# A change to a kernel

A Trainium2 kernel in raw Bass. Each change is traced through the code before it is run; then its result is given, and at the end why.

## The inputs

The reference program's inputs, by name, type and shape:

~~~text
L0_attn_x: float32 [4, 256, 256]
L0_attn_Wq: float32 [256, 256]
L0_attn_bq: float32 [256]
L0_attn_Wk: float32 [256, 256]
L0_attn_bk: float32 [256]
L0_attn_Wv: float32 [256, 256]
L0_attn_bv: float32 [256]
L0_attn_Wo: float32 [256, 256]
L0_attn_bo: float32 [256]
L0_ffn_router_weight: float32 [64, 256]
L0_ffn_gate_up_proj: float32 [64, 256, 192]
L0_ffn_down_proj: float32 [64, 96, 256]
L0_c: float32 [4, 256]
L0_wmod: float32 [256, 1536]
~~~

## The kernel

This version passes the check below. Parts that the changes do not touch are left out, as marked.

~~~python
import concourse.bass as bass
from concourse import mybir
from contextlib import ExitStack
def adaln_moe_program(nc, x, wqkvT, bias, woT, routerT, gate_up, down, cond, wmod,
                      rope, consts, token_ids, out):
    FP32, BF16, FP16 = mybir.dt.float32, mybir.dt.bfloat16, mybir.dt.float16
    I32, U32 = mybir.dt.int32, mybir.dt.uint32
    ACT, ALU, AX = mybir.ActivationFunctionType, mybir.AluOpType, mybir.AxisListType
    B, S, H = x.shape
    P = 128
    TPB = S // P
    HC = H // P
    NH = 16
    D = H // NH
    E, _, GU = gate_up.shape
    I = GU // 2
    K = 8
    CAP = 128
    TOK = B * S
    SLOTS = E * CAP
    ROW = H + 4
    NACC = 4
    ACCROWS = TOK + CAP
# ... lines 24 to 28 left out
    FAR = -3.0e38
    BIGSLOT = 2 * SLOTS
    slot_rows = nc.dram_tensor("slot_rows", [SLOTS, ROW], FP32, kind="Internal").ap()
    sums = [nc.dram_tensor(f"sum{a}", [ACCROWS, H], FP32, kind="Internal").ap() for a in range(NACC)]
    mod_dram = nc.dram_tensor("mod_rows", [B, 2 * H], FP32, kind="Internal").ap()
    ctx = ExitStack()
    with ctx:
        def sb(name, shape, dt=FP32):
            return ctx.enter_context(nc.sbuf_tensor(name, shape, dt))
        def sem(name):
            return ctx.enter_context(nc.semaphore(name))
# ... lines 40 to 42 left out
        rows = sb("rows", [P, TPB, ROW])
        cst = sb("cst", [P, 4 * P + NH + E])
        ident = cst[:, 0:P]
        tok = sb("tok", [P, B * TPB + 1], I32)
# ... lines 47 to 49 left out
        NXE = 8
# ... lines 51 to 68 left out
        xe = ffn([NXE, ROW])
        xeT = ffn([2, HC * CAP])
# ... lines 71 to 73 left out
        hidT = ffn([2, CAP], parts=I)
        gatew = ffn([NXE])
        meta = ffn([NXE, 4])
        ye = ffn([NACC, H])
        SC = TPB * S - P
        scratch = region(arena, EARLY * EW, E * EW)
        probT = scratch([2, 4 * SC])
        v_aug = scratch([TPB, NH, 32])
        qT = scratch([NH // 2, S], FP16)
# ... lines 83 to 86 left out
        q_split = scratch([TPB, NH, 4, D], FP16)
        k_split = scratch([TPB, NH, 4, D], FP16)
# ... lines 89 to 98 left out
        before = region(arena, EARLY * EW, EARLY * EW + 2 * 4 * SC)
        wmod_sb = before([HC, 6 * H])
        at = EARLY * EW + 2 * 4 * SC + TPB * NH * 32
        before = region(arena, at, at + NH * S // 4)
        bias_p = before([3, P], BF16, parts=4 * H // P)
        at += NH * S // 4 + HC * S + TPB * H + (TPB + 1) * 2 * H + TPB * NH * 4 * D
        before = region(arena, at, at + 8 * H)
        bias_f = before([2, P], parts=4 * H // P)
# ... lines 107 to 114 stand in the diff
        maskTb = early([P], BF16)
        prefixb = early([P], BF16)
        onesb = sb("onesb", [P, P], BF16)[:, :]
        pickb = early([NH, P], BF16)
        ones3 = early([P], BF16, parts=3)
        bias3 = early([4 * H], BF16, parts=3)
# ... lines 121 to 130 left out
        rmax = sb("rmax", [P, TPB, NH])
        negr = early([TPB, NH])
        neg2 = early([TPB, P // NH, NH], BF16)
        negT = early([S], BF16)
        rden = sb("rden", [P, TPB, NH])
        logit = early([TPB, E])
        logit_rep = early([TPB, E])
        top8 = sb("top8", [P, TPB, K])
        exp8 = sb("exp8", [P, TPB, K])
        sum8 = sb("sum8", [P, TPB])
        sel = early([TPB, E], BF16)
        seen = early([TPB + 1, E], BF16)
        code = early([2, TPB, E])
        code8 = sb("code8", [P, TPB, K])
        slot_idx = sb("slot_idx", [P, TPB, K], U32)
        bank = [ctx.enter_context(nc.psum_tensor(f"bank{i}", [P, 512], FP32)) for i in range(8)]
        bank16 = [b[:, :].bitcast(FP16) for b in bank]
        bankb = [b[:, :].bitcast(BF16) for b in bank]
# ... lines 149 to 194 left out
        p_s1 = sem("scores_for_max")
        v_max = sem("max_taken")
# ... lines 197 to 199 left out
        p_s2 = sem("scoresT_in_bank")
# ... lines 201 to 207 left out
        p_o = sem("o_proj_done")
        v_x2 = sem("x2_variance")
        a_rs2 = sem("rstd2_guess")
        v_nm = sem("rstd2_and_mean_ready")
        a_xn2 = sem("xn2_ready")
        p_rows = sem("h2_rows_in_bank")
        a_rows = sem("h2_rows_ready")
        p_h2T = sem("h2T_in_bank")
        a_h2T = sem("h2T_ready")
        p_log = sem("logits_in_bank")
        v_top = sem("top8_ready")
        a_sum = sem("sum8_ready")
# ... lines 220 to 222 left out
        v_rank = sem("ranks_bank_free")
        v_slot = sem("slots_ready")
        g_sent = sem("rows_moved")
        g_free = sem("rows_free")
        g_scat = sem("rows_scattered")
# ... lines 228 to 240 left out
        added = [sem(f"added{a}") for a in range(NACC)]
        sum_ld = [[sem(f"sums_loaded{a}_{b}") for b in range(B)] for a in range(NACC)]
# ... lines 243 to 245 left out
        part = arena[:, 0:NACC * B * TPB * H].rearrange("p (a b t h) -> p a b t h", a=NACC, b=B, t=TPB)
        def sum_of(e):
            return e % NACC
        def adds_before(e, a):
            return sum(1 for n in range(e) if sum_of(n) == a)
        ALL = range(TPB)
        chunks = [(g, 0, 4, 0) for g in range(4)] + [(g, i0, 2, 1) for g in range(4) for i0 in (0, 2)]
        def back_bank(what, alt):
# ... lines 254 to 259 stand in the diff
                    .broadcast_to([P, NH, 2, D]))
        block = ctx.enter_context(nc.Block())
        def linker(eng, chain):
            n = [0]
            def link(ins):
                n[0] += 1
                ins.then_inc(chain, 1)
                eng.wait_ge(chain, n[0])
            def clear():
                eng.sem_clear(chain)
# ... lines 270 to 272 left out
        def _(sp):
# ... lines 274 to 278 left out
            sp.dma_start(bias_f[:, 0, :], bias).then_inc(s_bias, 16)
            sp.dma_start(cst[:, :], consts).then_inc(s_c, 16)
            sp.dma_start(wqkv_sb, wqkvT.rearrange("(k p) n -> p k n", p=P)).then_inc(s_w, 16)
            sp.dma_start(rope_sb[:, :, :, :], rope.rearrange("(t p) a d -> p t a d", p=P)).then_inc(s_rt, 16)
            sp.dma_start(tok[:, :], token_ids).then_inc(s_rt, 16)
# ... lines 284 to 291 left out
            def load_experts(e0, n, s):
                some = bass.ds(e0, n)
# ... lines 294 to 299 left out
            def fill_slots(n):
                sp.dma_start(slot_rows[n * 1024:(n + 1) * 1024, :].rearrange("(e c) r -> c e r", c=CAP),
                             zero_row[:, None, :].broadcast_to([P, 8, ROW])).then_inc(s_fill, 16)
# ... lines 303 to 307 left out
            sp.dma_start(gaB, mod_dram[None, :, H:2 * H].broadcast_to([P, B, H])).then_inc(s_mb, 16)
            sp.dma_start(gbB[:, :, :], mod_dram[None, :, 0:H].broadcast_to([P, B, H])).then_inc(s_mb, 16)
            for n in range(2, 8):
                fill_slots(n)
            for a in range(NACC):
                sp.dma_start(sums[a].rearrange("(n p) h -> p n h", p=P),
                             zero_row[:, None, 0:H].broadcast_to([P, ACCROWS // P, H])).then_inc(s_fill, 16)
            for e0 in range(0, EARLY, GRP):
                load_experts(e0, GRP, s_ew)
            sp.wait_ge(v_slot, B * TPB)
            load_experts(EARLY, GRP, s_lw[0])
            sp.wait_ge(g_scat, 16 * K * B * TPB)
            def load_slots(i, j, first):
# ... lines 321 to 324 left out
                sp.dma_start(xe[:, j, :], slot_rows.rearrange("(e c) r -> c e r", c=CAP)[:, e, :]).then_inc(xe_ld[j], 16)
# ... lines 326 to 335 left out
            with sp.Fori(6, E // GRP) as i:
                load_eight(i, None, None, None)
            for a in range(NACC):
                sp.wait_ge(added[a], 16 * adds_before(E, a))
                for b in range(B):
                    sp.dma_start(part[:, a, b, :, :],
                                 sums[a][b * S:(b + 1) * S, :].rearrange("(t p) h -> p t h", p=P)
                                 ).then_inc(sum_ld[a][b], 16)
            for b in range(B):
                sp.wait_ge(v_out, b + 1)
                sp.dma_start(out[b].rearrange("(t p) h -> p t h", p=P), x_sb[:, bass.ts(b, TPB), :]).then_inc(s_out, 16)
            sp.wait_ge(s_out, 16 * B)
        @block.gpsimd
        def _(pool):
# ... lines 350 to 354 left out
            link(nc.gpsimd.tensor_copy(bias_p[:, 1, :], bias_f[:, 1, :]))
            link(nc.gpsimd.tensor_tensor(bias_f[:, 0, :], bias_f[:, 1, :], bias_p[:, 1, :], ALU.subtract))
            nc.gpsimd.tensor_copy(bias_p[:, 2, :], bias_f[:, 0, :]).then_inc(g_bias, 1)
            link(nc.gpsimd.memset(zero_row[:, :], 0.0))
# ... lines 359 to 368 stand in the diff
            nc.gpsimd.tensor_copy(ident16, ident)
            nc.gpsimd.memset(v_aug, 0.0).then_inc(g_zv, 1)
            pool.wait_ge(g_zv, 1)
            nc.gpsimd.memset(v_aug[:, :, :, D:D + 1], 1.0)
            nc.gpsimd.tensor_copy(identb, ident)
            nc.gpsimd.tensor_copy(maskb, cst[:, P:2 * P]).then_inc(g_csts, 1)
            nc.gpsimd.tensor_copy(maskTb, cst[:, 2 * P:3 * P])
            nc.gpsimd.tensor_copy(prefixb, cst[:, 3 * P:4 * P])
            nc.gpsimd.tensor_copy(pickb[:, :, :], cst[:, 4 * P:4 * P + NH, None].broadcast_to([P, NH, P])).then_inc(g_csts, 1)
# ... lines 378 to 384 left out
            pool.wait_ge(s_fill, 16 * (8 + NACC))
            def beside_last_attention(n):
# ... lines 387 to 389 left out
                elif n in (2, 3, 4, 5, 6, 7):
                    pool.wait_ge(p_s2, 12 * c + 2 * n - 3)
                elif n in (8, 9):
                    pool.wait_ge(p_pv, 4 * c + n - 5)
                elif n == 10:
                    pool.wait_ge(p_attq, TPB * B)
                elif n == 11:
                    pool.wait_ge(p_attT, B)
                elif n == 12:
                    pool.wait_ge(p_o, B)
                elif n == 13:
                    pool.wait_ge(v_x2, B)
                elif n == 14:
                    pool.wait_ge(v_nm, B)
                elif n == 15:
                    pool.wait_ge(p_h2T, B)
# ... lines 406 to 435 stand in the diff
                    pool.wait_ge(v_sel, it)
# ... lines 437 to 452 stand in the diff
                    pool.wait_ge(v_slot, TPB * b + t + 1)
                    for k in range(K):
                        if b < B - 2:
                            beside(b, K * t + k)
                        elif b == B - 2:
                            beside_last_attention(K * t + k)
# ... lines 459 to 479 stand in the diff
        def _(act):
            link, clear = linker(act, ach)
            act.wait_ge(s_ct, 16)
            nc.scalar.activation(condT[:, 1, :, :], condT[:, 0, :, :], ACT.Tanh, scale=0.5).then_inc(a_tanh, 1)
            nc.scalar.preload_act_table_set("natural_log_exp_and_others")
            def rstd_guess(rs):
                link(nc.scalar.activation(rs[:, 1, :], rs[:, 0, :], ACT.Ln))
                return nc.scalar.activation(rs[:, 2, :], rs[:, 1, :], ACT.Exp, scale=-0.5)
# ... lines 488 to 490 left out
            def front(it):
                act.wait_ge(p_xnT, it + 1)
                for k in range(HC):
                    nc.scalar.activation(h1T[:, k, :], bank[3][:, k * S:(k + 1) * S], ACT.Identity,
                                         bias=modT[:, k, bass.ts(it, 1)], scale=modT[:, 2 + k, bass.ts(it, 1)]).then_inc(a_h1T, 1)
            def high(it, t):
                act.wait_ge(v_rope, TPB * it + t + 1)
                nc.scalar.activation(q_split[:, t, :, 0:2, :], rope_part(t, 0), ACT.Copy).then_inc(a_hi, 1)
                nc.scalar.activation(k_split[:, t, :, 0::2, :], rope_part(t, 1), ACT.Copy).then_inc(a_hi, 1)
            def softmax(b, it):
                n = 0
                for g in range(4):
                    if g >= 2:
                        act.wait_ge(p_pv, 4 * b + g - 1)
                    for part in range(3):
                        act.wait_ge(p_s2, 12 * b + n + 1)
                        dst = probT[:, g % 2, part * 512:(part + 1) * 512]
                        nc.scalar.activation(dst, bank[4 + n % 3][:, :], ACT.Exp, scale=SCALE).then_inc(a_exp, 1)
# ... lines 509 to 511 left out
                    if g >= 2:
                        half = g - 2
                        act.wait_ge(p_pv, 4 * b + 2 * half + 2)
                        nc.scalar.activation(att_sb[:, half, :], bank[7][:, :], ACT.Copy).then_inc(a_att, 1)
            def v_copy(it):
                act.wait_ge(p_v, TPB * (it + 1))
                nc.scalar.activation(v_aug[:, :, :, 0:D], bank[3][:, :].rearrange("p (t h d) -> p t h d", t=TPB, h=NH),
                                     ACT.Copy).then_inc(a_vaug, 1)
            def k_copy(it, t):
                act.wait_ge(p_qkT, 4 * it + 2 * t + 2)
                src = bank16[(0, 3)[t]].rearrange("p (g q) -> p g q", q=P)
                for half in range(2):
                    r = slice(64 * half, 64 * half + 64)
                    nc.scalar.activation(kz[r, half::2, t * P:(t + 1) * P], src[r, :, :], ACT.Copy).then_inc(a_kT, 1)
            def att_copy(ts, n, alt):
                act.wait_ge(p_attT, n)
                q = slice(ts[0] * P, (ts[-1] + 1) * P)
                nc.scalar.activation(attT[:, :, q], back_bank("attT", alt)[:, :].rearrange("p (k q) -> p k q", k=HC)[:, :, q],
                                     ACT.Copy).then_inc(a_attT, 1)
            def rstd(ts, n):
                act.wait_ge(v_x2, n)
                rstd_guess(rs2[:, :, tiles(ts)]).then_inc(a_rs2, 1)
            def h2_normalise(b, ts, n):
                act.wait_ge(v_nm, n)
                for t in ts:
                    nc.scalar.activation(r2[:, t, :], x_sb[:, TPB * b + t, :], ACT.Identity, bias=rs2[:, 1, t:t + 1],
                                         scale=rs2[:, 3, t:t + 1]).then_inc(a_xn2, 1)
            def h2_copy(b, ts, n, alt):
                act.wait_ge(p_h2T, n)
                q = slice(ts[0] * P, (ts[-1] + 1) * P)
                for k in range(HC):
                    src = back_bank("h2T", alt)[:, k * S:(k + 1) * S]
                    nc.scalar.activation(h2T[:, k, q], src[:, q], ACT.Identity, bias=modT2[:, k, bass.ds(b, 1)],
# ... lines 545 to 557 stand in the diff
                nc.scalar.activation(negT, bankb[0][:, 0:S], ACT.Copy).then_inc(a_negT, 1)
            def statistics(n0, n1):
                for n in range(n0, n1):
                    link(nc.scalar.activation(dump[:, n % TPB, :], x_sb[:, n, :], ACT.Identity, scale=1.0 / H,
                                              accum_out=mv1[:, n, 0:1]))
                link(nc.scalar.activation(neg_mean[:, n0:n1], mv1[:, n0:n1, 0], ACT.Copy, scale=-1.0 / float(H) ** 0.5))
                for n in range(n0, n1):
                    last = nc.scalar.activation(dump[:, n % TPB, :], x_sb[:, n, :], ACT.Square, scale=1.0 / float(H) ** 0.5,
                                                bias=neg_mean[:, n:n + 1], accum_out=mv1[:, n, 1:2])
# ... lines 567 to 583 left out
            nc.scalar.activation(mod_rows[:, :], bank[7][0:B * 2 * HC, P:2 * P], ACT.Copy).then_inc(a_mod, 1)
# ... lines 585 to 587 left out
            def one_round(it, more):
# ... lines 589 to 591 left out
                att_copy(ALL, it, 0)
                k_copy(it, 1)
                if more:
                    front(it + 1)
                rstd(ALL, it)
# ... lines 597 to 603 stand in the diff
                one_round(it, True)
            clear()
            one_round(B - 1, False)
            softmax(B - 1, None)
            for t in ALL:
                att_copy((t,), B + t, t)
            rstd((0,), B)
            h2_normalise(B - 1, (0,), B)
            h2_copy(B - 1, (0,), B, 0)
# ... lines 613 to 622 stand in the diff
                if not last:
                    act.wait_ge(p_xeT, s + 1)
                    if not (first and j < 2):
                        act.wait_ge(p_gu, s - 1)
                    nc.scalar.activation(xeT[:, j % 2, :], bank[j % 2][:, 0:HC * CAP], ACT.Copy).then_inc(a_xeT, 1)
                if not (first and j < 1) and not (last and j > 0):
# ... lines 629 to 633 left out
                    nc.scalar.activation(tanhg[:, q % 2, :], bank[2 + q % 2][:, 0:I], ACT.Tanh, scale=0.5).then_inc(a_tg, 1)
                    if not first:
                        act.wait_ge(v_ye, s - GRP + (j == 0))
                    nc.scalar.activation(gatew[:, q:q + 1], bank[2 + q % 2][:, GU:GU + 1], ACT.Exp,
                                         bias=meta[:, q, 0:1]).then_inc(a_w, 1)
                if not (first and j < 2) and not (last and j > 1):
# ... lines 640 to 643 left out
                    nc.scalar.activation(hidT[:, q % 2, :], bank[4 + q % 2][0:I, 0:CAP], ACT.Copy).then_inc(a_hidT, 1)
            for j in range(GRP):
                expert_steps(0, j, True, False)
            with act.Fori(1, E // GRP) as i:
                for j in range(GRP):
                    expert_steps(i, j, False, False)
            for j in range(3):
                expert_steps(E // GRP, j, False, True)
        @block.tensor
        def _(pe):
            mm = nc.tensor.matmul
            def keep_warm(n, idle=bank[0]):
                for _ in range(n):
                    mm(idle[:, :], onesb, onesb[:, None, :].broadcast_to([P, 4, P]), start=True, stop=True)
            pe.wait_ge(v_ones, 1)
            keep_warm(10)
# ... lines 660 to 688 left out
            def qkv(it, t, what=(0, 1)):
                pe.wait_ge(a_h1T, HC * (it + 1))
                for n in what:
                    dst, c0, c1 = ((bank[1 + t][:, :], 0, 2 * H), (bank[3][:, t * H:(t + 1) * H], 2 * H, 3 * H))[n]
                    for k in range(HC):
                        mm(dst, h1T[:, k, t * P:(t + 1) * P], wqkv_sb[:, k, c0:c1], start=k == 0, stop=False)
                    if isinstance(it, int) and it == 0 and t == 0:
                        pe.wait_ge(s_b3, 48)
                    mm(dst, ones3, bias3[:, c0:c1], start=False, stop=True).then_inc((p_qkv, p_v)[n], 1)
# ... lines 698 to 706 left out
            def scores_for_max(it, n0, n1, b):
                for n in range(n0, n1):
                    g, i0, nh, qt = chunks[n]
                    if n in (0, 4):
                        pe.wait_ge(v_qT, TPB * it + qt + 1)
                        pe.wait_ge(a_kT, 2 * (TPB * it + qt + 1))
                    heads = groups[g][i0:i0 + nh]
                    bk = bank[4 + n % 3]
                    if n >= 3:
                        pe.wait_ge(v_max, 12 * it + n - 2)
                    w = (qt + 1) * P
                    view = bk[:, 0:len(heads) * w].rearrange("p (h k) -> p h k", k=w)
                    mm(view[:, :, w - P:w], identb, maskb[:, None, :].broadcast_to([P, len(heads), P]),
                       start=True, stop=False, skip_group_check=True)
                    for i, h in enumerate(heads):
                        last = mm(view[:, i, :], qT[:, h // 2, qt * P:(qt + 1) * P], kz[:, h, 0:w],
                                  start=False, stop=i == len(heads) - 1, skip_group_check=True)
                    last.then_inc(p_s1, 1)
            def neg_transposes(it):
                pe.wait_ge(v_neg, it + 1)
                if not isinstance(it, int) or it > 0:
                    pe.wait_ge(a_rows, it)
# ... lines 729 to 732 left out
            def attend(b):
                pe.wait_ge(a_negT, b + 1)
                n = 0
                def pv(g):
                    if g == 0:
                        pe.wait_ge(v_rank, b + 1)
# ... lines 739 to 741 left out
                    for kt in range(TPB):
                        for i, h in enumerate(groups[g]):
                            c = (g % 2) * S
                            src = (probT[:, g % 2, i * S:(i + 1) * S] if kt == 0 else
# ... lines 746 to 749 left out
                for g in range(4):
                    for heads, kt in ((groups[g][0:2], 0), (groups[g][2:4], 0), (groups[g], 1)):
# ... lines 752 to 763 left out
                        last.then_inc(p_s2, 1)
# ... lines 765 to 782 left out
            def o_proj(ts, n, alt):
                pe.wait_ge(a_attT, n)
                for t in ts:
                    dst = back_bank("o", alt)[:, t * H:(t + 1) * H]
# ... lines 787 to 789 left out
                last.then_inc(p_o, 1)
            def h2_transposes(b, ts, n, alt):
                for t in ts:
                    pe.wait_ge(a_xn2, TPB * b + t + 1)
                    for k in range(HC):
                        last = nc.tensor.transpose(back_bank("h2T", alt)[:, k * S + t * P:k * S + (t + 1) * P],
                                                   r2[:, t, k * P:(k + 1) * P], ident)
                last.then_inc(p_h2T, 1)
            def rows_transposes(ts, alt):
                for t in ts:
                    for k in range(HC):
                        last = nc.tensor.transpose(back_bank("h2T", alt)[:, t * H + k * P:t * H + (k + 1) * P],
                                                   h2T[:, k, t * P:(t + 1) * P], ident)
                last.then_inc(p_rows, 1)
            def router(ts, n, alt):
                pe.wait_ge(a_h2T, HC * n)
                for t in ts:
                    for k in range(HC):
                        last = mm(back_bank("router", alt)[:, t * E:(t + 1) * E], h2T[:, k, t * P:(t + 1) * P],
                                  router_sb[:, k, :], start=k == 0, stop=k == HC - 1)
                last.then_inc(p_log, 1)
            def ranks(ts, n, alt):
                pe.wait_ge(v_sel, n)
                for t in ts:
                    dst = back_bank("router", alt)[:, 256 + t * E:256 + (t + 1) * E]
                    mm(dst, prefixb, sel[:, t, :], start=True, stop=False)
                    last = mm(dst, onesb, seen[:, t, :], start=False, stop=True)
                last.then_inc(p_cum, 1)
            def one_round(it, more):
# ... lines 819 to 821 left out
                att_transposes(b)
                split_transposes(it, 1)
                out_transposes(b, ALL, 0)
                scores_for_max(it, 0, 2, b)
                o_proj(ALL, it, 0)
# ... lines 827 to 836 stand in the diff
                rows_transposes(ALL, 0)
                scores_for_max(it, 9, 11, b)
                if more:
                    qkv(it + 1, 1, (0,))
                else:
                    keep_warm(4, bank[3])
                ranks(ALL, it, 0)
                scores_for_max(it, 11, 12, b)
                if more:
                    qkv(it + 1, 1, (1,))
                else:
                    keep_warm(6, bank[3])
                neg_transposes(it)
            front(0)
            keep_warm(2)
            pe.wait_ge(s_w, 16)
            qkv(0, 0, (0,))
            qkv(0, 1, (0,))
            qkv(0, 0, (1,))
            qkv(0, 1, (1,))
# ... lines 857 to 861 left out
            scores_for_max(0, 0, 3, None)
            front(1)
            scores_for_max(0, 3, 6, None)
            qkv(1, 0, (0,))
            scores_for_max(0, 6, 9, None)
            mod_transpose()
            qkv(1, 0, (1,))
            scores_for_max(0, 9, 12, None)
            qkv(1, 1, (0,))
            pe.wait_ge(g_csts, 2)
            neg_transposes(0)
            qkv(1, 1, (1,))
# ... lines 874 to 880 left out
            for t in ALL:
                out_transposes(B - 1, (t,), t)
                o_proj((t,), B + t, t)
            keep_warm(4, bank[4])
            h2_transposes(B - 1, (0,), B, 0)
            router((0,), B, 0)
            rows_transposes((0,), 0)
            keep_warm(2, bank[3])
            h2_transposes(B - 1, (1,), B + 1, 1)
            ranks((0,), B, 0)
            router((1,), B + 1, 1)
# ... lines 892 to 899 stand in the diff
                s = GRP * i + j
                if not last_:
                    pe.wait_ge(xe_ld[j], 16 * i + 16)
                    if not (first and j < 2):
                        pe.wait_ge(a_xeT, s - 1)
                    for k in range(HC):
                        last = nc.tensor.transpose(bank[j % 2][:, k * CAP:(k + 1) * CAP], xe[:, j, k * P:(k + 1) * P], ident)
                    last.then_inc(p_xeT, 1)
                if not (first and j < 1) and not (last_ and j > 0):
# ... lines 909 to 913 left out
                    for k in range(HC):
                        last = mm(bank[2 + q % 2][:, 0:GU + 1], xeT[:, q % 2, k * CAP:(k + 1) * CAP],
                                  expert_w[:, s - 1, k * (GU + 1):(k + 1) * (GU + 1)], start=k == 0, stop=k == HC - 1)
                    last.then_inc(p_gu, 1)
                if not (first and j < 2) and not (last_ and j > 1):
# ... lines 919 to 922 left out
                    nc.tensor.transpose(bank[4 + q % 2][0:I, 0:CAP], hid[:, q % 2, :], ident).then_inc(p_hidT, 1)
                if not (first and j < 3):
# ... lines 925 to 928 left out
                    mm(bank[6 + q % 2][:, 0:H], hidT[:, q % 2, :], expert_w[0:I, s - 3, HC * (GU + 1):EW],
# ... lines 930 to 936 left out
            half = (E - EARLY) // GRP // 2
# ... lines 938 to 949 left out
        def _(dve):
# ... lines 951 to 955 left out
            V.tensor_scalar(condT[:, 3, :, :], condT[:, 2, :, :], 0.5, None, ALU.mult).then_inc(v_silu, 1)
            def statistics(n0, n1):
# ... lines 958 to 961 left out
                V.tensor_scalar(rs1[:, 0, n0:n1], mv1[:, n0:n1, 1], EPS, None, ALU.add).then_inc(v_var1, 1)
# ... lines 963 to 970 left out
            def modulation_front():
# ... lines 972 to 974 left out
                V.tensor_scalar(modT[:, 2:4, :], modv[:, 2:4, :], 1.0, None, ALU.add).then_inc(v_modT, 1)
            def modulation_columns():
# ... lines 977 to 985 left out
                V.scalar_tensor_tensor(g, mod_t[:, 1, :, :], 0.25, mod_t[:, 0, :, :], ALU.max,
                                       ALU.mult).then_inc(v_mod, 1)
# ... lines 988 to 996 left out
            def rope_tile(it, t):
# ... lines 998 to 1009 left out
                V.tensor_tensor(rope1[:, t, :], rope1[:, t, :], rope2, ALU.add).then_inc(v_rope, 1)
# ... lines 1011 to 1016 left out
            def q_copy(it, t):
                dve.wait_ge(p_qkT, 4 * it + 2 * t + 1)
                src = bank16[(1, 2)[t]].rearrange("p (g q) -> p g q", q=P)
                V.tensor_copy(qT[:, :, t * P:(t + 1) * P], src).then_inc(v_qT, 1)
            def maxima(it, n0, n1):
                for n in range(n0, n1):
                    g, i0, nh, qt = chunks[n]
                    par, half = g // 2, g % 2
                    dve.wait_ge(p_s1, 12 * it + n + 1)
                    w = (qt + 1) * P
                    src = bank[4 + n % 3][:, 0:nh * w].rearrange("p (h k) -> p h k", k=w)
                    h0 = par + 8 * half + 2 * i0
                    V.tensor_reduce(rmax[:, qt, h0:h0 + 2 * nh - 1:2], src, AX.X, ALU.max).then_inc(v_max, 1)
            def split_maxima(it):
                dve.wait_ge(v_max, 12 * (it + 1))
                link(V.tensor_scalar(negr[:, :, :], rmax[:, :, :], -1.0, None, ALU.mult))
                link(V.tensor_copy(neg2[:, :, 0, :], negr[:, :, :]))
                V.tensor_tensor(neg2[:, :, 1, :], negr[:, :, :], neg2[:, :, 0, :], ALU.subtract).then_inc(v_neg, 1)
            def attention_out(b):
                for t in range(TPB):
                    dve.wait_ge(p_attq, TPB * b + t + 1)
                    src = bank[4 + t][:, :].rearrange("p (m c) -> p m c", c=32)
                    link(V.reciprocal(rden[:, t, :], src[:, :, D]))
                    dst = att_tok[:, t, :].rearrange("p (m par d) -> p par m d", par=2, d=D)
                    V.tensor_tensor(dst, src[:, :, 0:D].rearrange("p (par m) d -> p par m d", par=2),
                                    rden[:, t, :].rearrange("p (par m o) -> p par m o", par=2, o=1).broadcast_to([P, 2, NH // 2, D]),
                                    ALU.mult).then_inc(v_att, 1)
            def residual(b, ts, n, alt):
                dve.wait_ge(p_o, n)
                dve.wait_ge(s_mb, 32)
                for_all = tiles(ts)
                xb = x_sb[:, bass.ds(TPB * b + ts[0], len(ts)), :]
                link(V.tensor_tensor(r2[:, for_all, :], back_bank("o", alt)[:, :].rearrange("p (t h) -> p t h", t=TPB)[:, for_all, :],
                                     mrow(b, ts), ALU.mult))
                link(V.tensor_tensor(xb, xb, r2[:, for_all, :], ALU.add))
# ... lines 1052 to 1055 left out
                V.tensor_scalar(rs2[:, 0, for_all], mv2[:, for_all, 1], EPS, None, ALU.add).then_inc(v_x2, 1)
            def finish_rstd(ts, n):
                a = tiles(ts)
                dve.wait_ge(a_rs2, n)
                refine(rs2[:, :, a])
# ... lines 1061 to 1098 stand in the diff
            plain_link, plain_clear = link, clear
            def link(ins):
                chain_count[0] += 1
                plain_link(ins)
            def clear():
                chain_count[0] = 0
                plain_clear()
            def mrow(b, ts):
                return gaB[:, bass.ts(b, 1), :].broadcast_to([P, len(ts), H])
            normalise(0)
            modulation_front()
            V.memset(seen[:, :, :], 0.0).then_inc(v_rank, 1)
            dve.wait_ge(v_rank, 1)
# ... lines 1112 to 1128 left out
            V.tensor_scalar(rs1[:, 0, 2 * TPB:], mv1[:, 2 * TPB:, 1], EPS, None, ALU.add).then_inc(v_var1, 1)
# ... lines 1130 to 1133 left out
            def one_round(it, more):
# ... lines 1135 to 1174 left out
            def expert_steps(i, j, first, last_):
                s = GRP * i + j
                if not last_:
                    dve.wait_ge(xe_ld[j], 16 * i + 16)
                    if not first:
                        dve.wait_ge(added[j % NACC], 16 * (2 * i - 1 + j // NACC))
                    V.tensor_copy(meta[:, j, 0:3], xe[:, j, H:H + 3]).then_inc(v_meta, 1)
                if not (first and j < 1) and not (last_ and j > 0):
# ... lines 1183 to 1188 left out
                    V.scalar_tensor_tensor(hid[:, q % 2, :], hid0[:, q % 2, :], 0.5, gu[:, I:GU],
                                           ALU.mult, ALU.mult).then_inc(v_hid, 1)
                if not (first and j < 3):
# ... lines 1192 to 1194 left out
                    if not (first and j < 3 + NACC):
                        dve.wait_ge(added[q % NACC], 16 * (2 * i + (-1 if j < 3 else (j - 3) // NACC)))
                    V.tensor_scalar(ye[:, q % NACC, :], bank[6 + q % 2][:, 0:H], gatew[:, q:q + 1], meta[:, q, 1:2],
                                    ALU.mult, ALU.mult).then_inc(v_ye, 1)
# ... lines 1199 to 1226 left out
def kernel(**inputs):
# ... lines 1228 to 1232 left out
    B, S, H = a["attn_x"].shape
    D, P, E, CAP = 16, 128, a["ffn_router_weight"].shape[0], 128
# ... lines 1235 to 1272 left out
~~~

## The check

Each version is built for the chip and then run in the instruction-level simulator with its race detector on. The run must end, and the outputs must be finite and agree with the reference within bounds. A version can fail by a data race, a semaphore race, a deadlock, NaN or inf, wrong values, a read of memory that it has not written, or a refusal by the build. The simulator fills memory that was never written with NaN and refuses most reads of bytes that still belong to an earlier tile.

## Change 1, to the kernel above

~~~diff
--- before.py
+++ after.py
@@ -107,8 +107,10 @@
         early = region(stage, 0, stage.shape[1])
         rope_sb = sb("rope_sb", [P, TPB, 2, D])
         kz = sb("kz", [P, NH, S], FP16)
-        sent = early([TPB, ROW])
-        sent_idx = early([TPB, K], U32)
+        sent = early([2, TPB, ROW])
+        sent_idx = early([2, TPB, K], U32)
+        rows2 = early([TPB, ROW])
+        slot_idx2 = early([TPB, K], U32)
         ident16 = early([P], FP16)
         identb = early([P], BF16)
         maskb = early([P], BF16)
@@ -254,6 +256,14 @@
             return bank[{"attT": (6, 3), "o": (7, 1), "h2T": (0, 2), "router": (7, 1)}[what][alt]]
         def tiles(ts):
             return slice(ts[0], ts[-1] + 1)
+        def own_rows(b):
+            return isinstance(b, int) and b == B - 2
+        def rows_of(b):
+            return rows2 if own_rows(b) else rows
+        def slots_of(b):
+            return slot_idx2 if own_rows(b) else slot_idx
+        def wait_rows_free(eng, b):
+            eng.wait_ge(g_free, 1 if own_rows(b) else B - 1 if isinstance(b, int) else b + 1)
         r2 = rope2.rearrange("p (t h) -> p t h", t=TPB)
         def rope_part(t, n):
             return (rope1[:, t, n * H:(n + 1) * H].rearrange("p (h o d) -> p h o d", h=NH, o=1)
@@ -359,10 +369,12 @@
             pool.wait_ge(s_rt, 32)
             nc.gpsimd.tensor_copy(zero_row[:, H + 2:H + 3].bitcast(I32), tok[:, B * TPB:B * TPB + 1]).then_inc(s_zero, 1)
             def fresh_rows(b):
-                nc.gpsimd.memset(rows[:, :, H + 3:H + 4], 0.0)
-                nc.gpsimd.tensor_copy(rows[:, :, H + 2:H + 3].bitcast(I32),
-                                      tok[:, TPB * b:TPB * (b + 1)].rearrange("p (t o) -> p t o", o=1)).then_inc(g_free, 1)
-            fresh_rows(0)
+                r = rows_of(b)
+                nc.gpsimd.memset(r[:, :, H + 3:H + 4], 0.0)
+                return nc.gpsimd.tensor_copy(r[:, :, H + 2:H + 3].bitcast(I32),
+                                             tok[:, TPB * b:TPB * (b + 1)].rearrange("p (t o) -> p t o", o=1))
+            fresh_rows(B - 2)
+            fresh_rows(0).then_inc(g_free, 1)
             pool.wait_ge(v_xn, 1)
             nc.gpsimd.memset(kz[:, :, :].bitcast(FP32), 0.0)
             pool.wait_ge(s_c, 16)
@@ -406,30 +418,26 @@
             def beside(b, n):
                 c = b + 1
                 it = b + 2
-                if n == 1:
-                    pool.wait_ge(p_s2, 12 * c + 7)
-                elif n == 2:
-                    pool.wait_ge(p_s2, 12 * c + 10)
-                elif n == 3:
-                    pool.wait_ge(p_s2, 12 * c + 12)
+                if n in (1, 2, 3):
+                    pool.wait_ge(p_s2, 12 * c + 5 + 2 * n)
                 elif n == 4:
                     pool.wait_ge(p_pv, 4 * c + 4)
                 elif n == 5:
                     pool.wait_ge(p_attq, TPB * c + TPB)
                 elif n == 6:
-                    pool.wait_ge(p_s1, 12 * it + 2)
+                    pool.wait_ge(p_s1, 12 * it + 1)
                 elif n == 7:
-                    pool.wait_ge(p_o, it)
+                    pool.wait_ge(v_max, 12 * it + 2)
                 elif n == 8:
-                    pool.wait_ge(p_s1, 12 * it + 5)
+                    pool.wait_ge(p_s1, 12 * it + 3)
                 elif n == 9:
                     pool.wait_ge(v_x2, it)
                 elif n == 10:
-                    pool.wait_ge(v_max, 12 * it + 4)
+                    pool.wait_ge(v_nm, it)
                 elif n == 11:
-                    pool.wait_ge(p_s1, 12 * it + 6)
+                    pool.wait_ge(p_h2T, it)
                 elif n == 12:
-                    pool.wait_ge(v_max, 12 * it + 6)
+                    pool.wait_ge(v_max, 12 * it + 7)
                 elif n == 13:
                     pool.wait_ge(p_log, it)
                 elif n == 14:
@@ -437,16 +445,15 @@
                 elif n == 15:
                     pool.wait_ge(v_max, 12 * it + 10)
             def scatter(b):
-                src, idx = rows, slot_idx
-                pool.wait_ge(g_free, b + 1)
-                if b < B - 1:
-                    pool.wait_ge(a_rows, b + 1)
+                src, idx = rows_of(b), slots_of(b)
+                wait_rows_free(pool, b)
+                pool.wait_ge(a_rows, b + 1)
+                if b < B - 2:
                     pool.wait_ge(v_slot, TPB * (b + 1))
-                    nc.gpsimd.tensor_copy(sent_idx[:, :, :], slot_idx[:, :, :])
-                    nc.gpsimd.tensor_copy(sent[:, :, :], rows[:, :, :]).then_inc(g_sent, 1)
+                    nc.gpsimd.tensor_copy(sent_idx[:, b, :, :], idx[:, :, :])
+                    nc.gpsimd.tensor_copy(sent[:, b, :, :], src[:, :, :]).then_inc(g_sent, 1)
                     pool.wait_ge(g_sent, b + 1)
-                    fresh_rows(b + 1)
-                    src, idx = sent, sent_idx
+                    src, idx = sent[:, b, :, :], sent_idx[:, b, :, :]
                 for t in range(TPB):
                     if b == B - 1:
                         pool.wait_ge(a_rows, B + t)
@@ -459,21 +466,23 @@
                         pool.indirect_dma_start(
                             slot_rows, bass.IndirectOffsetOnAxis(ap=idx[:, t, k:k + 1], axis=0),
                             src[:, t, :], None, bounds_check=SLOTS - 1, oob_is_err=False).then_inc(g_scat, 16)
+                        if b < B - 2 and (t, k) == (0, 0):
+                            fresh_rows((1, B - 1)[b]).then_inc(g_free, 1)
             for b in range(B):
                 scatter(b)
-                if b < B - 2:
-                    pool.wait_ge(g_scat, 16 * K * (b + 1) * TPB)
             pool.wait_ge(g_scat, 16 * K * B * TPB)
             router_columns(EARLY, E)
             def add_expert(e):
                 a, j = sum_of(e), e % GRP
                 pool.wait_ge(v_ye, e + 1)
+                where = bass.IndirectOffsetOnAxis(ap=meta[:, j, 2:3].bitcast(U32), axis=0)
                 if adds_before(e, a):
                     pool.wait_ge(added[a], 16 * adds_before(e, a))
-                pool.indirect_dma_start(
-                    sums[a], bass.IndirectOffsetOnAxis(ap=meta[:, j, 2:3].bitcast(U32), axis=0),
-                    ye[:, j % NACC, :], None, bounds_check=ACCROWS - 1, oob_is_err=True,
-                    compute_op=ALU.add).then_inc(added[a], 16)
+                    pool.indirect_dma_start(sums[a], where, ye[:, j % NACC, :], None, bounds_check=ACCROWS - 1,
+                                            oob_is_err=True, compute_op=ALU.add).then_inc(added[a], 16)
+                else:
+                    pool.indirect_dma_start(sums[a], where, ye[:, j % NACC, :], None, bounds_check=ACCROWS - 1,
+                                            oob_is_err=True).then_inc(added[a], 16)
             for e in range(E):
                 add_expert(e)
         @block.scalar
@@ -545,13 +554,13 @@
                                          scale=modT2[:, HC + k, bass.ds(b, 1)]).then_inc(a_h2T, 1)
             def rows_copy(b, ts, n, alt):
                 act.wait_ge(p_rows, n)
-                act.wait_ge(g_free, b + 1)
+                wait_rows_free(act, b)
                 src = back_bank("h2T", alt)[:, :].rearrange("p (t h) -> p t h", t=TPB)
-                nc.scalar.activation(rows[:, tiles(ts), 0:H], src[:, tiles(ts), :], ACT.Copy).then_inc(a_rows, 1)
-            def exp_sums(ts, n):
+                nc.scalar.activation(rows_of(b)[:, tiles(ts), 0:H], src[:, tiles(ts), :], ACT.Copy).then_inc(a_rows, 1)
+            def exp_sums(b, ts, n):
                 act.wait_ge(v_top, n)
                 for t in ts:
-                    nc.scalar.activation(exp8[:, t, :], top8[:, t, :], ACT.Exp, bias=rows[:, t, H:H + 1],
+                    nc.scalar.activation(exp8[:, t, :], top8[:, t, :], ACT.Exp, bias=rows_of(b)[:, t, H:H + 1],
                                          accum_out=sum8[:, t:t + 1]).then_inc(a_sum, 1)
             def negs(it):
                 act.wait_ge(p_negT, it + 1)
@@ -597,7 +606,7 @@
                 h2_normalise(it - 1, ALL, it)
                 h2_copy(it - 1, ALL, it, 0)
                 rows_copy(it - 1, ALL, it, 0)
-                exp_sums(ALL, it)
+                exp_sums(it - 1, ALL, it)
                 negs(it)
             with act.Fori(1, B - 1) as it:
                 clear()
@@ -613,10 +622,10 @@
             rstd((1,), B + 1)
             h2_normalise(B - 1, (1,), B + 1)
             rows_copy(B - 1, (0,), B, 0)
-            exp_sums((0,), B)
+            exp_sums(B - 1, (0,), B)
             h2_copy(B - 1, (1,), B + 1, 1)
             rows_copy(B - 1, (1,), B + 1, 1)
-            exp_sums((1,), B + 1)
+            exp_sums(B - 1, (1,), B + 1)
             nc.scalar.preload_act_table_set("exp_and_others")
             def expert_steps(i, j, first, last):
                 s = GRP * i + j
@@ -827,10 +836,13 @@
                 scores_for_max(it, 2, 5, b)
                 if more:
                     front(it + 1)
-                    qkv(it + 1, 0)
+                    qkv(it + 1, 0, (0,))
                 else:
-                    keep_warm(8)
-                scores_for_max(it, 5, 7, b)
+                    keep_warm(6)
+                scores_for_max(it, 5, 6, b)
+                if more:
+                    qkv(it + 1, 0, (1,))
+                scores_for_max(it, 6, 7, b)
                 h2_transposes(b, ALL, it, 0)
                 scores_for_max(it, 7, 9, b)
                 router(ALL, it, 0)
@@ -892,8 +904,9 @@
             rows_transposes((1,), 1)
             ranks((1,), B + 1, 1)
             pe.wait_ge(v_slot, TPB * B)
+            keep_warm(30, bank[4])
             pe.wait_ge(g_scat, 16 * K * B * TPB)
-            keep_warm(7, bank[4])
+            keep_warm(3, bank[4])
             pe.wait_ge(g_rcol, HC)
             pe.wait_ge(s_ew, 16 * 3 * EARLY // GRP)
             def expert_steps(i, j, first, last_):
@@ -1061,38 +1074,42 @@
                 V.scalar_tensor_tensor(rs2[:, 1, a], mv2[:, a, 0], -1.0, rs2[:, 3, a], ALU.mult, ALU.mult).then_inc(v_nm, 1)
             def picks(b, ts, n, alt):
                 a = tiles(ts)
-                dve.wait_ge(g_free, b + 1)
+                wait_rows_free(dve, b)
                 dve.wait_ge(p_log, n)
-                link(V.tensor_copy(logit[:, a, :], back_bank("router", alt)[:, 0:TPB * E].rearrange("p (t e) -> p t e", t=TPB)[:, a, :]))
-                for t in ts:
-                    link(V.max(top8[:, t, :], logit[:, t, :]))
-                V.tensor_scalar(rows[:, a, H:H + 1], top8[:, a, 0:1], -1.0, None, ALU.mult).then_inc(v_top, 1)
-                for t in ts:
-                    link(V.match_replace(logit_rep[:, t, :], top8[:, t, :], logit[:, t, :], FAR))
-                last = V.tensor_tensor(sel[:, a, :], logit[:, a, :], logit_rep[:, a, :], ALU.not_equal)
-                for t in ts:
-                    if t + 1 < TPB:
-                        link(last)
-                        last = V.tensor_tensor(seen[:, t + 1, :], seen[:, t, :], sel[:, t, :], ALU.add)
+                lg = back_bank("router", alt)[:, 0:TPB * E].rearrange("p (t e) -> p t e", t=TPB)
+                if not isinstance(n, int):
+                    link(V.tensor_copy(logit[:, a, :], lg[:, a, :]))
+                    lg = logit
+                for t in ts:
+                    link(V.max(top8[:, t, :], lg[:, t, :]))
+                for t in ts:
+                    link(V.match_replace(logit_rep[:, t, :], top8[:, t, :], lg[:, t, :], FAR))
+                last = V.tensor_tensor(sel[:, a, :], lg[:, a, :], logit_rep[:, a, :], ALU.not_equal)
+                if len(ts) == TPB:
+                    link(last)
+                    last = V.tensor_tensor(seen[:, 1, :], seen[:, 0, :], sel[:, 0, :], ALU.add)
                 last.then_inc(v_sel, 1)
+                V.tensor_scalar(rows_of(b)[:, a, H:H + 1], top8[:, a, 0:1], -1.0, None, ALU.mult).then_inc(v_top, 1)
                 dve.wait_ge(v_sel, n)
+                if ts == (0,):
+                    link(V.tensor_tensor(seen[:, 1, :], seen[:, 0, :], sel[:, 0, :], ALU.add))
+                base = cst[:, None, 4 * P + NH:4 * P + NH + E].broadcast_to([P, len(ts), E])
+                link(V.tensor_tensor(code[:, 1, a, :], sel[:, a, :], base, ALU.mult))
             def slots(b, ts, n, alt):
                 a = tiles(ts)
+                dve.wait_ge(a_sum, TPB * b + ts[-1] + 1)
+                link(V.reciprocal(rows_of(b)[:, a, H + 1], sum8[:, a]))
                 dve.wait_ge(p_cum, n)
                 rank = back_bank("router", alt)[:, 256:256 + TPB * E].rearrange("p (t e) -> p t e", t=TPB)[:, a, :]
-                link(V.scalar_tensor_tensor(code[:, 0, a, :], rank, float(CAP), sel[:, a, :], ALU.is_le, ALU.mult))
-                base = cst[:, None, 4 * P + NH:4 * P + NH + E].broadcast_to([P, len(ts), E])
-                V.scalar_tensor_tensor(code[:, 1, a, :], rank, -1.0, base, ALU.mult, ALU.add).then_inc(v_rank, 1)
+                link(V.scalar_tensor_tensor(code[:, 0, a, :], rank, -1.0, code[:, 1, a, :], ALU.mult, ALU.add))
+                V.scalar_tensor_tensor(code[:, 0, a, :], rank, float(CAP), code[:, 0, a, :], ALU.is_le, ALU.mult).then_inc(v_rank, 1)
                 dve.wait_ge(v_rank, n + 1)
-                link(V.tensor_tensor(code[:, 0, a, :], code[:, 0, a, :], code[:, 1, a, :], ALU.mult))
                 if len(ts) == TPB:
                     link(V.tensor_tensor(seen[:, 0, :], seen[:, TPB - 1, :], sel[:, TPB - 1, :], ALU.add))
                 for t in ts:
                     link(V.max(code8[:, t, :], code[:, 0, t, :]))
-                dve.wait_ge(a_sum, TPB * b + ts[-1] + 1)
-                link(V.reciprocal(rows[:, a, H + 1], sum8[:, a]))
-                for t in ts:
-                    V.tensor_scalar(slot_idx[:, t, :], code8[:, t, :], -1.0, float(BIGSLOT), ALU.mult, ALU.add).then_inc(v_slot, 1)
+                for t in ts:
+                    V.tensor_scalar(slots_of(b)[:, t, :], code8[:, t, :], -1.0, float(BIGSLOT), ALU.mult, ALU.add).then_inc(v_slot, 1)
             def n_chain():
                 return chain_count[0]
             chain_count = [0]
~~~

### Trace

1. Hunks in order.
- `sent` and `sent_idx` gain a leading 2; `rows2` and `slot_idx2` are new, all in `early`.
- Helpers `own_rows`, `rows_of`, `slots_of`, `wait_rows_free` (`g_free`).
- `fresh_rows` loses its increment; it is called for `B - 2`, then for 0 with `g_free`.
- `beside` gets new wait points on `p_s2`, `p_s1`, `v_max`, `v_nm`, `p_h2T`.
- `scatter`: sources, waits and the place of `fresh_rows`; the `g_scat` wait between scatters goes; the first add of each sum becomes a plain write.
- ACT: `rows_copy` and `exp_sums` use `rows_of(b)`.
- PE: the v half of `qkv(it + 1, 0)` moves; `keep_warm` counts change (banks 0 and 4).
- DVE: `picks` may read logits in banks 7 and 1; `v_top` moves after `v_sel`; the `code` arithmetic and the `a_sum` wait move.

2. Sizes. `(1, B - 1)[b]` under `b < B - 2` and the leading 2 of `sent` fit B=4. `chunks`, with query tiles 0 and 1, gives TPB=2. `bank[3][:, k * S:(k + 1) * S]` gives HC=2, H=256, ROW=260. Growth is 2080+64 bytes for `sent` and `sent_idx`, and as much for `rows2` and `slot_idx2`: 4288 bytes per partition. The size of `stage` and the body of `region` are left out, so no total can be formed.

3. Does every `g_free` wait have its increment? Pool: `fresh_rows(0)` makes 1; scatter(0) calls `fresh_rows(1)`, making 2; scatter(1) calls `fresh_rows(3)`, making 3. Waits: b=0 asks 1, b=1 asks 2, b=2 asks 1, b=3 asks `B - 1` = 3. Only Pool increments. In ACT's Fori, b is symbolic and runs over 0 and 1, so `own_rows` is false there. The peeled `one_round(B - 1, False)` gives the integer 2 and selects `rows2`. DVE's calls are in left-out lines. The counts agree.

4. Is `rows2` complete when sent? Columns 0:H come from ACT (`a_rows`, third increment; scatter(2) waits 3). Column H comes from `picks`, and H+1 from the linked reciprocal, before the `v_slot` increments that scatter(2) waits for per tile. H+2 and H+3 come from `fresh_rows(B - 2)`, which has no increment of its own. Pool's later `fresh_rows(0)` copy does increment, and scatter waits `g_free` at 1. Each Q7 core starts an instruction after its own share of the former one, and completion needs all eight cores, as the Trainium skill's GPSIMD page states; so the later completion covers the earlier writes. `slot_idx2` is written by DVE before `v_slot`. Every column has a writer.

5. Can `rows` be overwritten while scatter(0) or scatter(1) uses it? The copies into `sent[:, b]` and `sent_idx[:, b]` end with `then_inc(g_sent, 1)`, and `pool.wait_ge(g_sent, b + 1)` precedes the DMAs. `fresh_rows` follows the first DMA, which reads `sent`, not `rows`. DVE and ACT enter the next use of `rows` only after the matching `g_free`: b=1 after the copy of b=0, b=3 after the copy of b=1. `slot_idx` is covered likewise, because `picks` waits `g_free` before `slots` of that b.

6. The removed `g_scat` wait protected a single `sent`. With b=0 in half 0 and b=1 in half 1, no half is reused. Batches 2 and 3 read `rows2` and `rows`, which no later batch overwrites. SP loads `xe` only after `16 * K * B * TPB` on `g_scat`, so even if `ffn` overlays `early` those reads are over.

7. Do the new `beside` waits close a cycle? scatter(0): c=1, it=2. It waits `p_s2` 19, 21, 23; `p_s1` 25 and 27; `v_max` 26, 31, 34; `v_nm`, `p_h2T` and `p_log` 2. Those belong to round 2, handling batch 1, which needs `g_free` 2. That increment sits at (t,k)=(0,0), and `beside(0, 0)` has no branch for n=0, so it is given first. scatter(1): it=3, the largest printed `v_max` is 46 of 48; batch 2 needs only `g_free` 1, and batch 3's 3 is given at its (0,0). In scatter(2) `g_free` 3 is already given. n=14 is unchanged. No cycle appears.

8. scatter(3): `a_rows` at least 4 is now waited before the loop; t=0 waited 4 anyway, t=1 waits 5. ACT makes 3 in the rounds, then 4 and 5.

9. Plain first add: `adds_before` is 0 for e=0..3. Pool has already waited `s_fill` for `8 + NACC` DMAs, so the zero fill precedes the write. Unlisted rows stay zero, so writing equals adding to zero. The next add waits `added[a]` at 16. Repeated indices would differ, but the accumulate form needed unique ones too: the DMA page says a duplicate lands only one addend.

10. PE move. v for t=0 goes to `bank[3][:, 0:H]` after `scores_for_max(it, 5, 6, b)`. The earlier readers of bank 3 are ACT's `v_copy(it)`, `k_copy(it, 1)` and `front(it + 1)`, which precede the `a_h1T` count `qkv` waits. The printed reader of v waits `p_v` at `TPB * (it + 1)`, which needs t=1 as well, later in both orders. `keep_warm(30, bank[4])` follows `v_slot` at TPB*B, when attention output from bank 4 has been consumed.

11. DVE reading PSUM directly: operands and banks. For integer n, `V.max` has one PSUM input. `match_replace` has `top8` in SBUF and `lg` in PSUM. `not_equal` takes `lg` and `logit_rep` in SBUF, hence one PSUM tensor. Could PE write bank 7 meanwhile? In round 3, after `router` come `rows_transposes` (bank 0), scores (banks 4 to 6), `keep_warm` (bank 3), then `ranks`, which waits `v_sel`. The increment follows the last `lg` read. In the tail, `ranks((0,), B, 0)` waits `v_sel` at B before writing bank 7; `router((1,), B + 1, 1)` uses bank 1, and its `ranks` waits B+1. Neither bank conflicts.

12. Same-engine hazards in `picks`: maxima and replacements are linked. With both tiles, `link(last)` precedes the `seen[:, 1, :]` sum. In the tail, `dve.wait_ge(v_sel, n)` precedes it. The tail's late write of `seen[:, 1, :]` does not meet PE's `ranks((0,))`, which reads `seen[:, 0, :]`; `ranks((1,))` needs the later `v_sel` B+1. `code[:, 1]` is linked after that wait.

13. Does the earlier `a_sum` wait hang DVE? `exp_sums` needs `v_top`, given in `picks`, and follows `rows_copy`, whose `p_rows` comes before `ranks` on PE. In the tail ACT reaches `exp_sums` for tile 0 after `h2_normalise` of tile 1. `ranks((0,))` already followed `h2_transposes` of tile 1, so the former `p_cum` wait needed the same progress. The wait demands nothing newer.

14. Values. The old code was (rank<=CAP)*sel*(base-rank). Now it is (rank<=CAP)*(sel*base-rank). Selected columns agree. Unselected ones give -rank or 0, never above 0. All eight selected entries are at least 0, provided base exceeds rank as the old form also required, so the top eight hold no negative value. Zero maps to `BIGSLOT`, beyond `SLOTS - 1`, and is skipped. Both rank reads precede `v_rank`; the first is linked, and the second is waited before `max`.

15. Weighing: no fault was met. The riskiest new access is the direct read of logits in bank 7 across several DVE instructions, closed by `last.then_inc(v_sel, 1)` and `pe.wait_ge(v_sel, n)`. What remains is the unseen room in `stage` and the unseen DVE call sites. A pass is forecast.

Verdict before the run: it passes the check (chance of passing: 84 in 100).

### Result

The version deadlocked.

~~~text
DeadlockException: Deadlock detected!
simulate(): machine quiescent with 19 timeline(s) still parked — deadlock:
  Core 0: PL waits for an instruction of its own.
  The program has branches, so an instruction said to be still to come may never run.
  Core 0: PL is stuck at I-473 (EventSemaphore, just before kernel.py:453): rows_free (Sem179) is 1 and must be >= 3. PL I-482 (TensorCopy, kernel.py:374) would add 1, but comes 7 instructions after 
~~~

## Trying a fix

Pool (PL) is stuck at I-473, kernel.py:453, with `rows_free`, which is `g_free`, at 1 and at least 3 required. The 1 comes from `fresh_rows(0).then_inc(g_free, 1)`. Pool's `for b in range(B)` is unrolled, so b=0 is an integer, and `B - 1 if isinstance(b, int)` in the new `wait_rows_free` asks B-1 = 3. The next increment, I-482, is likely the `fresh_rows` copy inside the same `scatter(0)`, behind the wait; the message is cut after "7 instructions after". Step 3 counted 1 and 2 for b=0 and b=1, which only a symbolic b gets. Integer b=1 would ask 3 too, before its own increment. The repair must give B-1 only to the last batch and b+1 to batches 0 and 1. The helper serves all engines, so one line suffices.

~~~diff
--- before.py
+++ after.py
@@ -264,5 +264,5 @@
             return slot_idx2 if own_rows(b) else slot_idx
         def wait_rows_free(eng, b):
-            eng.wait_ge(g_free, 1 if own_rows(b) else B - 1 if isinstance(b, int) else b + 1)
+            eng.wait_ge(g_free, 1 if own_rows(b) else B - 1 if isinstance(b, int) and b == B - 1 else b + 1)
         r2 = rope2.rearrange("p (t h) -> p t h", t=TPB)
         def rope_part(t, n):
~~~

Pool's four waits on `g_free` become 1, 2, 1 and 3, and before them it has given 1, 2, 3 and 3, so none waits for a later Pool instruction. Symbolic batches still ask b+1, and the peeled calls keep 1 and 3. No tile grows. The deadlock came early and may have hidden a fault in the new `beside` waits, the removed `g_scat` wait or the direct logit reads; the printed lines show none. Chance of passing: 86 in 100.

The patched version passed the check.

The passing run confirms the cause in the simulator; the patched version was not run on a chip. The patch cures the fault: Pool's waits now ask 1, 2, 1 and 3, and nothing of the change is given up. "The helper serves all engines" is too wide: its printed callers are Pool, ACT and DVE. That DVE's peeled calls keep 1 and 3 is a guess at left-out lines. No run tested the other hunks alone.

## Why change 1 failed

The deciding rule, from the code and the message, is that an in-order stream cannot pass a wait that needs an increment standing after it in that same stream. Before the change, Pool's `pool.wait_ge(g_free, b + 1)` asked at each batch only for increments already given earlier in its own stream. A chip would hang too: the Trainium skill's page on debugging hangs names unsatisfiable semaphore waits as a cause. No chip run is shown.

The trace in hindsight. Step 3 went wrong: "Waits: b=0 asks 1, b=1 asks 2, b=2 asks 1, b=3 asks `B - 1` = 3." Its values for b=2 and b=3 are right, but b=0 and b=1 were given the value `b + 1` without evaluating the conditional for Pool's integers. The step looked at the type for ACT's calls only; the Pool loop is printed in the same diff. In the patched version its four values hold.

Step 7 inherited the error: "`beside(0, 0)` has no branch for n=0, so it is given first" and "No cycle appears". The increment at (0,0) stands after `wait_rows_free(pool, b)` and was never reached.

To carry over. When a semaphore target chooses by `isinstance(b, int)`, evaluate it at every caller with the type that caller passes, Python loops as well as `Fori`, and check that reaching the result never needs an increment that stands after the wait on that same engine.
